# A change to a kernel

A Trainium2 kernel in raw Bass. Each change is traced through the code before it is run; then its result is given, and at the end why.

## The inputs

From the reference program:

~~~python
kernel_name = 'mk_conv_seq_d1_conv_nchw256_r4_248427'
_drawn_inputs = setup_inputs
def setup_inputs(seed: int=0):
    np.random.seed(seed)
    _w = jnp.asarray
    def _rec_inputs():
        import jax
        import jax.numpy as jnp
        _gk = jax.random.key(seed)
        x = 7.22e-05 + 1 * jax.random.normal(jax.random.fold_in(_gk, 1), (8, 64, 16, 16), jnp.float32)
        return x
    x = _rec_inputs()
    def _L0_conv_setup():
        import jax, jax.numpy as jnp
        import numpy as np
        EPS = 1e-05
        GROUPS = 32
        def group_norm(x, w, b):
            B, C, H, W = x.shape
            g = GROUPS
            xr = x.reshape(B, g, C // g, H * W)
            mean = xr.mean(axis=(2, 3), keepdims=True)
            var = xr.var(axis=(2, 3), keepdims=True)
            h = ((xr - mean) / jnp.sqrt(var + EPS)).reshape(B, C, H, W)
            return h * w[None, :, None, None] + b[None, :, None, None]
        key = jax.random.key(seed)
        ks = jax.random.split(key, 7)
        B, C, H, W = (8, 64, 16, 16)
        d = C // 8
        x = jax.random.normal(ks[0], (B, C, H, W), dtype=jnp.float32)
        norm_w = 1.0 + 0.1 * jax.random.normal(ks[1], (C,), dtype=jnp.float32)
        norm_b = 0.1 * jax.random.normal(ks[2], (C,), dtype=jnp.float32)
        s = 1.0 / np.sqrt(C)
        Wq = jax.random.normal(ks[3], (d, C), dtype=jnp.float32) * s
        Wk = jax.random.normal(ks[4], (d, C), dtype=jnp.float32) * s
        Wv = jax.random.normal(ks[5], (C, C), dtype=jnp.float32) * s
        Wproj = jax.random.normal(ks[6], (C, C), dtype=jnp.float32) * s
        gamma = jnp.full((1,), 0.5, dtype=jnp.float32)
        return {'x': x, 'norm_w': norm_w, 'norm_b': norm_b, 'Wq': Wq, 'Wk': Wk, 'Wv': Wv, 'Wproj': Wproj, 'gamma': gamma}
    _L0_conv_all = _L0_conv_setup()
    _L0_conv_in = {k: v for k, v in _L0_conv_all.items() if k in ('norm_w', 'norm_b', 'Wq', 'Wk', 'Wv', 'Wproj', 'gamma')}
    del _L0_conv_all
    return {'x': x, 'L0_conv_norm_w': _L0_conv_in['norm_w'], 'L0_conv_norm_b': _L0_conv_in['norm_b'], 'L0_conv_Wq': _L0_conv_in['Wq'], 'L0_conv_Wk': _L0_conv_in['Wk'], 'L0_conv_Wv': _L0_conv_in['Wv'], 'L0_conv_Wproj': _L0_conv_in['Wproj'], 'L0_conv_gamma': _L0_conv_in['gamma']}
def setup_inputs(seed=0):
    import zlib
    import numpy as np
    out = dict(_drawn_inputs(seed))
    spreads = {}
    factors = {'L0_conv_norm_w': 2.878}
    for name, (base, spread) in spreads.items():
        noise = np.random.default_rng([zlib.crc32(name.encode()), seed]).standard_normal(out[name].shape)
        drawn = base * np.exp(spread * noise) if base else spread * noise
        out[name] = jnp.asarray(drawn.astype(out[name].dtype))
    for name, factor in factors.items():
        out[name] = (out[name] * factor).astype(out[name].dtype)
    return out
~~~

## The kernel

This version passes the check below.

~~~python
from contextlib import ExitStack
import concourse.bass as bass
from concourse import mybir
ALU = mybir.AluOpType
ACT = mybir.ActivationFunctionType
AX_X = mybir.AxisListType.X
F32 = mybir.dt.float32
F32R = mybir.dt.float32r
BF16 = mybir.dt.bfloat16
B, C, HH, WW = 8, 64, 16, 16
N = HH * WW
GROUPS = 32
CPG = C // GROUPS
D = C // 8
EPS = 1e-5
SCALE = float(D) ** -0.5
P = 128
PAIRS = B // 2
QUADS = B // 4
PARTS = 4
ROWS = PARTS * D
NH = N // P
NORM_W, NORM_B, GAMMA, QMASK, KMASK = range(5)
WQ = KMASK + 1
WK = WQ + 2 * ROWS
WV = WK + 2 * ROWS
WPROJ = WV + P
PACK_COLS = WPROJ + P
WARM = (3968, 640, 1536, 512, 1024)
def build_attention(nc, x, pack, out):
    x_pairs = x.rearrange("(j s) c n -> j (s c) n", s=2)
    out_pairs = out.rearrange("(j s) c n -> j (s c) n", s=2)
    with ExitStack() as ctx:
        def sb(name, shape, dt=F32):
            return ctx.enter_context(nc.sbuf_tensor(name, shape, dt))
        def bank(name):
            return ctx.enter_context(nc.psum_tensor(name, [P, 512], F32))
        def sem(name):
            return ctx.enter_context(nc.semaphore(name))
        X = sb("X", [P, PAIRS, N])
        par = sb("par", [P, PACK_COLS])
        zeros = sb("zeros", [P, 512], BF16)
        neg_half_g = sb("neg_half_g", [P, P])
        ident = sb("ident", [P, P])
        exponent = sb("exponent", [P, 2])
        warm_exp = sb("warm_exp", [P, 1])
        stats = sb("stats", [P, PAIRS, 6])
        mv = sb("mv", [P, PAIRS, 2])
        dev = sb("dev", [P, PAIRS])
        dev2 = sb("dev2", [P, PAIRS])
        var = sb("var", [P, PAIRS])
        negm_w = sb("negm_w", [P, PAIRS])
        rstd = sb("rstd", [P, PAIRS])
        mul = sb("mul", [P, PAIRS])
        add = sb("add", [P, PAIRS])
        H = sb("H", [P, PAIRS, N])
        WU = sb("WU", [P, P])
        QKhi = sb("QKhi", [P, QUADS, 2 * N], F32R)
        Qs = sb("Qs", [P, QUADS, N], F32R)
        Ks = sb("Ks", [P, QUADS, N], F32R)
        WQS = sb("WQS", [P, 2 * ROWS])
        U = sb("U", [P, PAIRS, NH, P])
        negmax = sb("negmax", [P, B, NH])
        den = sb("den", [P, B, NH])
        rec = sb("rec", [P, B, NH])
        E = sb("E", [P, B, NH, N])
        A = sb("A", [P, B, NH, N])
        AT = sb("AT", [P, B, NH, N])
        Y = sb("Y", [P, PAIRS, N])
        bank_t = [bank("t0"), bank("t1")]
        bank_q, bank_k = bank_t
        bank_s = [bank(f"s{i}") for i in range(4)]
        bank_u = bank("bank_u")
        bank_o = bank("bank_o")
        bank_gn = [bank_s[3], bank_s[2]]
        bank_m = bank_o
        last = PAIRS - 1
        outputs = [(p, slice(0, N), (bank_o, bank_u)[p % 2]) for p in range(last)]
        outputs += [(last, slice(0, P), bank_u), (last, slice(P, N), bank_o)]
        x_in = [sem(f"x_in{j}") for j in range(PAIRS)]
        par_in = sem("par_in")
        zeros_set, neg_g_set, ident_set = sem("zeros_set"), sem("neg_g_set"), sem("ident_set")
        exponent_set, wq_scaled, pool_chain = sem("exponent_set"), sem("wq_scaled"), sem("pool_chain")
        stats_done, mv_done, group_stats = sem("stats_done"), sem("mv_done"), sem("group_stats")
        dev_done, dev2_done, var_done, negm_w_done = sem("dev_done"), sem("dev2_done"), sem("var_done"), sem("negm_w_done")
        rstd_done, mul_done, add_done = sem("rstd_done"), sem("mul_done"), sem("add_done")
        h_dve, h_act = sem("h_dve"), sem("h_act")
        wu_ready, wu_kept = sem("wu_ready"), sem("wu_kept")
        qk_ready, qk_high, qk_stacked = sem("qk_ready"), sem("qk_high"), sem("qk_stacked")
        u_ready, u_kept = sem("u_ready"), sem("u_kept")
        s_ready, max_done, exp_done = sem("s_ready"), sem("max_done"), sem("exp_done")
        rec_done, normed = sem("rec_done"), sem("normed")
        turned, at_even, at_odd = sem("turned"), sem("at_even"), sem("at_odd")
        pv_ready = sem("pv_ready")
        y_done, y_out = sem("y_done"), sem("y_out")
        block = ctx.enter_context(nc.Block())
        @block.sync
        def _(sp):
            for j in (0, 2):
                sp.dma_start(X[:, j, :], x_pairs[j]).then_inc(x_in[j], 16)
            for j in range(last):
                sp.wait_ge(y_done, j + 1)
                sp.dma_start(out_pairs[j], Y[:, j, :]).then_inc(y_out, 16)
            for h in range(NH):
                tokens = slice(h * P, (h + 1) * P)
                sp.wait_ge(y_done, PAIRS + h)
                sp.dma_start(out_pairs[last][:, tokens], Y[:, last, tokens]).then_inc(y_out, 16)
            sp.wait_ge(y_out, 16 * (last + NH))
        @block.gpsimd
        def _(pool):
            nc.gpsimd.memset(ident[:], 0.0).then_inc(pool_chain, 1)
            nc.gpsimd.memset(neg_half_g[:], -1.0 / CPG).then_inc(pool_chain, 1)
            pool.wait_ge(pool_chain, 1)
            nc.gpsimd.affine_select(out=ident[:], in_=ident[:], compare_op=ALU.not_equal, fill=1.0, base=0,
                                    pattern=[[-1, P]], channel_multiplier=1).then_inc(ident_set, 1)
            blocks = neg_half_g[:].rearrange("p (g c) -> p g c", c=CPG)
            pool.wait_ge(pool_chain, 2)
            nc.gpsimd.affine_select(out=blocks, in_=blocks, compare_op=ALU.is_ge, fill=0.0, base=0,
                                    pattern=[[-CPG, P // CPG], [0, CPG]], channel_multiplier=1).then_inc(pool_chain, 1)
            pool.wait_ge(pool_chain, 3)
            nc.gpsimd.affine_select(out=blocks, in_=blocks, compare_op=ALU.is_ge, fill=0.0, base=CPG - 1,
                                    pattern=[[CPG, P // CPG], [0, CPG]], channel_multiplier=-1).then_inc(neg_g_set, 1)
            nc.gpsimd.memset(exponent[:], -0.5).then_inc(exponent_set, 1)
            pool.wait_ge(par_in, 16)
            nc.gpsimd.tensor_scalar(WQS[:], par[:, WQ:WQ + 2 * ROWS], SCALE, None, ALU.mult).then_inc(wq_scaled, 1)
            pool.wait_ge(exponent_set, 1)
            for q in range(QUADS):
                two = slice(2 * q, 2 * q + 2)
                pool.wait_ge(var_done, q + 1)
                nc.gpsimd.tensor_tensor(rstd[:, two], var[:, two], exponent[:], ALU.pow).then_inc(rstd_done, 1)
        @block.scalar
        def _(act):
            for j in (1, 3):
                act.dma_start(X[:, j, :], x_pairs[j]).then_inc(x_in[j], 16)
            act.dma_start(par[:], pack).then_inc(par_in, 16)
            act.wait_ge(zeros_set, 1)
            nc.scalar.activation(warm_exp[:], zeros[:, 0:1], ACT.Exp)
            def keep_high(q, t):
                act.wait_ge(qk_ready, 2 * q + t + 1)
                nc.scalar.copy(QKhi[:, q, t * N:(t + 1) * N], (bank_q, bank_k)[t][:, 0:N]).then_inc(qk_high, 1)
            def norm_odd(q):
                j = 2 * q + 1
                act.wait_ge(mul_done, q + 1)
                act.wait_ge(add_done, 2 * q + 1)
                act.wait_ge(x_in[j], 16)
                nc.scalar.activation(H[:, j, :], X[:, j, :], ACT.Identity, bias=add[:, j:j + 1],
                                     scale=mul[:, j:j + 1]).then_inc(h_act, 1)
            def keep_u(q):
                act.wait_ge(u_ready, q + 1)
                nc.scalar.copy(U[:, 2 * q:2 * q + 2, :, :].rearrange("p j h c -> p (j h c)"), bank_u[:]).then_inc(u_kept, 1)
            def exps(b):
                act.wait_ge(max_done, b + 1)
                for h in range(NH):
                    nc.scalar.activation(E[:, b, h, :], bank_s[b % 4][:, h * N:(h + 1) * N], ACT.Exp,
                                         bias=negmax[:, b, h:h + 1], accum_out=den[:, b, h:h + 1]).then_inc(exp_done, 1)
            def keep_turned(b):
                act.wait_ge(turned, b + 1)
                nc.scalar.copy(AT[:, b, :, :].rearrange("p m n -> p (m n)"),
                               bank_t[b % 2][:]).then_inc((at_even, at_odd)[b % 2], 1)
            def keep_wu():
                act.wait_ge(wu_ready, 1)
                nc.scalar.activation(WU[:], bank_m[:, 0:P], ACT.Copy,
                                     scale=par[:, GAMMA:GAMMA + 1]).then_inc(wu_kept, 1)
            norm_odd(0)
            keep_wu()
            norm_odd(1)
            keep_high(0, 0)
            keep_high(0, 1)
            keep_u(0)
            keep_high(1, 0)
            exps(0)
            keep_high(1, 1)
            exps(1)
            keep_u(1)
            for b in range(2, B):
                exps(b)
                keep_turned(b - 2)
            keep_turned(B - 2)
        @block.vector
        def _(dve):
            nc.vector.memset(zeros[:], 0.0).then_inc(zeros_set, 1)
            def channel_stats(q):
                for j in (2 * q, 2 * q + 1):
                    dve.wait_ge(x_in[j], 16)
                    nc.vector.bn_stats(stats[:, j, :], X[:, j, :]).then_inc(stats_done, 1)
                for j in (2 * q, 2 * q + 1):
                    dve.wait_ge(stats_done, j + 1)
                    nc.vector.bn_aggr(mv[:, j, :], stats[:, j, :]).then_inc(mv_done, 1)
            def group_var(q):
                two = slice(2 * q, 2 * q + 2)
                dve.wait_ge(group_stats, q + 1)
                neg = bank_gn[q][:, 0:4].rearrange("p (j t) -> p t j", t=2)
                nc.vector.tensor_tensor(dev[:, two], neg[:, 0, :], mv[:, two, 0], ALU.add).then_inc(dev_done, 1)
                dve.wait_ge(dev_done, q + 1)
                nc.vector.tensor_tensor(dev2[:, two], dev[:, two], dev[:, two], ALU.mult).then_inc(dev2_done, 1)
                dve.wait_ge(dev2_done, q + 1)
                nc.vector.scalar_tensor_tensor(out=var[:, two], in0=dev2[:, two], scalar=EPS, in1=neg[:, 1, :],
                                               op0=ALU.add, op1=ALU.subtract).then_inc(var_done, 1)
                if q == 0:
                    dve.wait_ge(par_in, 16)
                nc.vector.tensor_scalar(negm_w[:, two], neg[:, 0, :], par[:, NORM_W:NORM_W + 1], None,
                                        ALU.mult).then_inc(negm_w_done, 1)
            def affine(q):
                j = 2 * q
                dve.wait_ge(rstd_done, q + 1)
                nc.vector.tensor_scalar(mul[:, j:j + 2], rstd[:, j:j + 2], par[:, NORM_W:NORM_W + 1], None,
                                        ALU.mult).then_inc(mul_done, 1)
                dve.wait_ge(negm_w_done, q + 1)
                for i in (1, 0):
                    nc.vector.tensor_scalar(add[:, j + i:j + i + 1], negm_w[:, j + i:j + i + 1],
                                            rstd[:, j + i:j + i + 1], par[:, NORM_B:NORM_B + 1], ALU.mult,
                                            ALU.add).then_inc(add_done, 1)
                dve.wait_ge(mul_done, q + 1)
                dve.wait_ge(add_done, 2 * q + 2)
                nc.vector.tensor_scalar(H[:, j, :], X[:, j, :], mul[:, j:j + 1], add[:, j:j + 1], ALU.mult,
                                        ALU.add).then_inc(h_dve, 1)
            def stack(q):
                for t, (dst, src, mask) in enumerate(((Qs, bank_q, QMASK), (Ks, bank_k, KMASK))):
                    dve.wait_ge(qk_high, 2 * q + t + 1)
                    nc.vector.scalar_tensor_tensor(out=dst[:, q, :], in0=QKhi[:, q, t * N:(t + 1) * N].bitcast(F32),
                                                   scalar=par[:, mask:mask + 1], in1=src[:, 0:N],
                                                   op0=ALU.mult, op1=ALU.add).then_inc(qk_stacked, 1)
            def row_max(b):
                dve.wait_ge(s_ready, b + 1)
                nc.vector.tensor_reduce(negmax[:, b, :], bank_s[b % 4][:].rearrange("p (h m) -> p h m", h=NH),
                                        AX_X, ALU.max, negate=True).then_inc(max_done, 1)
            def reciprocal(b):
                dve.wait_ge(exp_done, NH * (b + 1))
                nc.vector.reciprocal(rec[:, b, :], den[:, b, :]).then_inc(rec_done, 1)
            def normalize(b):
                dve.wait_ge(rec_done, b + 1)
                for h in range(NH):
                    nc.vector.tensor_scalar(A[:, b, h, :], E[:, b, h, :], rec[:, b, h:h + 1], None,
                                            ALU.mult).then_inc(normed, 1)
            def keep_turned(b):
                dve.wait_ge(turned, b + 1)
                nc.vector.tensor_copy(AT[:, b, :, :].rearrange("p m n -> p (m n)"), bank_t[b % 2][:]).then_inc(at_odd, 1)
            def residual(n):
                p, tokens, bank = outputs[n]
                dve.wait_ge(pv_ready, n + 1)
                nc.vector.tensor_tensor(Y[:, p, tokens], bank[:, tokens], X[:, p, tokens],
                                        ALU.add).then_inc(y_done, 1)
            channel_stats(0)
            channel_stats(1)
            group_var(0)
            group_var(1)
            affine(0)
            affine(1)
            stack(0)
            row_max(0)
            row_max(1)
            stack(1)
            for b in range(B):
                reciprocal(b)
                if b + 2 < B:
                    row_max(b + 2)
                normalize(b)
                if b % 2 == 1 and b >= 5:
                    residual(b // 2 - 2)
            residual(last - 1)
            keep_turned(B - 1)
            for h in range(NH):
                residual(last + h)
        @block.tensor
        def _(pe):
            pe.wait_ge(zeros_set, 1)
            def keep_warm(stage, bank):
                left = WARM[stage]
                while left > 0:
                    n = min(left, 512)
                    nc.tensor.matmul(bank[:, 0:n], zeros[:, 0:P], zeros[:, 0:n], start=True, stop=True)
                    left -= n
            def weights_u():
                pe.wait_ge(par_in, 16)
                nc.tensor.matmul(bank_m[:, 0:P], par[:, WV:WV + P], par[:, WPROJ:WPROJ + P], start=True,
                                 stop=True).then_inc(wu_ready, 1)
            def group_stats_of(q):
                if q == 0:
                    pe.wait_ge(neg_g_set, 1)
                pe.wait_ge(mv_done, 2 * q + 2)
                nc.tensor.matmul(bank_gn[q][:, 0:4], neg_half_g[:],
                                 mv[:, 2 * q:2 * q + 2, :].rearrange("p j t -> p (j t)"), start=True,
                                 stop=True).then_inc(group_stats, 1)
            def project_qk(q):
                if q == 0:
                    pe.wait_ge(wq_scaled, 1)
                pe.wait_ge(h_dve, q + 1)
                pe.wait_ge(h_act, q + 1)
                if q >= 1:
                    pe.wait_ge(qk_stacked, 2 * q)
                for dst, w in ((bank_q, WQS[:]), (bank_k, par[:, WK:WK + 2 * ROWS])):
                    for i, j in enumerate((2 * q, 2 * q + 1)):
                        mm = nc.tensor.matmul(dst[2 * ROWS * i:2 * ROWS * (i + 1), 0:N], w, H[:, j, :], start=True, stop=True)
                    mm.then_inc(qk_ready, 1)
            def project_u(q):
                if q == 0:
                    pe.wait_ge(wu_kept, 1)
                else:
                    pe.wait_ge(u_kept, q)
                for i, j in enumerate((2 * q, 2 * q + 1)):
                    for h in range(NH):
                        k = (i * NH + h) * P
                        mm = nc.tensor.matmul(bank_u[:, k:k + P], H[:, j, h * P:(h + 1) * P], WU[:], start=True,
                                              stop=True)
                mm.then_inc(u_ready, 1)
            def scores_by_query(p):
                if p % 2 == 0:
                    pe.wait_ge(qk_stacked, p + 2)
                for b in (2 * p, 2 * p + 1):
                    if p >= 2:
                        pe.wait_ge(exp_done, NH * (b - 3))
                    r = ROWS * (b % 4)
                    for h in range(NH):
                        mm = nc.tensor.matmul(bank_s[b % 4][:, h * N:(h + 1) * N],
                                              Qs[r:r + ROWS, b // 4, h * P:(h + 1) * P], Ks[r:r + ROWS, b // 4, :],
                                              start=True, stop=True)
                    mm.then_inc(s_ready, 1)
            def turn_attention(b):
                if b == 0:
                    pe.wait_ge(ident_set, 1)
                    pe.wait_ge(qk_stacked, 2 * QUADS)
                if b >= 2:
                    pe.wait_ge((at_even, at_odd)[b % 2], b // 2)
                for h in range(NH):
                    pe.wait_ge(normed, NH * b + h + 1)
                    for m in range(NH):
                        mm = nc.tensor.transpose(bank_t[b % 2][:, m * N + h * P:m * N + (h + 1) * P],
                                                 A[:, b, h, m * P:(m + 1) * P], ident[:])
                mm.then_inc(turned, 1)
            def weigh_values(n):
                p, tokens, bank = outputs[n]
                pe.wait_ge(at_even, p + 1)
                pe.wait_ge(at_odd, p + 1)
                if p % 2 == 0:
                    pe.wait_ge(u_kept, p // 2 + 1)
                if n == 0:
                    pe.wait_ge(wu_kept, 1)
                if n == 1:
                    pe.wait_ge(u_kept, QUADS)
                if n >= 2:
                    pe.wait_ge(y_done, n - 1)
                for m in range(NH):
                    for i in range(2):
                        mm = nc.tensor.matmul(bank[i * C:(i + 1) * C, tokens], U[:, p, m, i * C:(i + 1) * C],
                                              AT[:, 2 * p + i, m, tokens], start=(m == 0), stop=(m == NH - 1))
                mm.then_inc(pv_ready, 1)
            keep_warm(0, bank_s[0])
            group_stats_of(0)
            keep_warm(1, bank_s[0])
            group_stats_of(1)
            keep_warm(2, bank_s[0])
            weights_u()
            project_qk(0)
            project_u(0)
            keep_warm(3, bank_s[0])
            scores_by_query(0)
            project_qk(1)
            project_u(1)
            scores_by_query(1)
            for p in range(PAIRS):
                if p + 2 < PAIRS:
                    scores_by_query(p + 2)
                turn_attention(2 * p)
                if p >= 1:
                    weigh_values(p - 1)
                turn_attention(2 * p + 1)
            for h in range(NH):
                weigh_values(last + h)
def pack_parameters(norm_w, norm_b, Wq, Wk, Wv, Wproj, gamma, np):
    pack = np.zeros((P, PACK_COLS), np.float32)
    part = (np.arange(P) % ROWS) // D
    pack[:, QMASK] = np.where(part >= 2, -1.0, 0.0)
    pack[:, KMASK] = np.where(part % 2 == 1, -1.0, 0.0)
    for s in range(2):
        rows = slice(s * C, (s + 1) * C)
        pack[rows, NORM_W], pack[rows, NORM_B] = norm_w, norm_b
        for part in range(PARTS):
            k = s * ROWS + part * D
            pack[rows, WQ + k:WQ + k + D] = Wq.T
            pack[rows, WK + k:WK + k + D] = Wk.T
        pack[rows, WV + s * C:WV + (s + 1) * C] = Wv
        pack[rows, WPROJ + s * C:WPROJ + (s + 1) * C] = Wproj.T
    pack[:, GAMMA] = gamma[0]
    return pack
def kernel(x, L0_conv_norm_w, L0_conv_norm_b, L0_conv_Wq, L0_conv_Wk, L0_conv_Wv, L0_conv_Wproj, L0_conv_gamma):
    import numpy as np
    import concourse.bacc as bacc
    from concourse.bass_utils import run_bass_kernel_spmd
    x = np.ascontiguousarray(x).reshape(B, C, N)
    pack = pack_parameters(*(np.asarray(v) for v in (L0_conv_norm_w, L0_conv_norm_b, L0_conv_Wq, L0_conv_Wk,
                                                      L0_conv_Wv, L0_conv_Wproj, L0_conv_gamma)), np)
    nc = bacc.Bacc("TRN2", target_bir_lowering=False, num_devices=1)
    arrays = {"x_dram": x, "pack_dram": pack}
    args = [nc.dram_tensor(name, v.shape, F32, kind="ExternalInput").ap() for name, v in arrays.items()]
    out = nc.dram_tensor("out_dram", (B, C, N), F32, kind="ExternalOutput").ap()
    build_attention(nc, *args, out)
    got = run_bass_kernel_spmd(nc, [arrays], core_ids=[0])
    return got.results[0]["out_dram"].reshape(B, C, HH, WW)
~~~

## The check

Each version is built for the chip and then run in the instruction-level simulator with its race detector on. The run must end, and the outputs must be finite and agree with the reference within bounds. A version can fail by a data race, a semaphore race, a deadlock, NaN or inf, wrong values, a read of memory that it has not written, or a refusal by the build. The simulator fills memory that was never written with NaN and refuses most reads of bytes that still belong to an earlier tile.

## Change 1, to the kernel above

~~~diff
--- before.py
+++ after.py
@@ -27,6 +27,7 @@
 WPROJ = WV + P
 PACK_COLS = WPROJ + P
 WARM = (3968, 640, 1536, 512, 1024)
+COPIED_BY_DVE = (2, 5, 7)
 def build_attention(nc, x, pack, out):
     x_pairs = x.rearrange("(j s) c n -> j (s c) n", s=2)
     out_pairs = out.rearrange("(j s) c n -> j (s c) n", s=2)
@@ -64,8 +65,9 @@
         den = sb("den", [P, B, NH])
         rec = sb("rec", [P, B, NH])
         E = sb("E", [P, B, NH, N])
-        A = sb("A", [P, B, NH, N])
-        AT = sb("AT", [P, B, NH, N])
+        ET = sb("ET", [P, B, NH, N])
+        share = sb("share", [P, PAIRS, N])
+        O = sb("O", [P, PAIRS, N])
         Y = sb("Y", [P, PAIRS, N])
         bank_t = [bank("t0"), bank("t1")]
         bank_q, bank_k = bank_t
@@ -89,8 +91,8 @@
         qk_ready, qk_high, qk_stacked = sem("qk_ready"), sem("qk_high"), sem("qk_stacked")
         u_ready, u_kept = sem("u_ready"), sem("u_kept")
         s_ready, max_done, exp_done = sem("s_ready"), sem("max_done"), sem("exp_done")
-        rec_done, normed = sem("rec_done"), sem("normed")
-        turned, at_even, at_odd = sem("turned"), sem("at_even"), sem("at_odd")
+        rec_done, rec_turned, share_kept, scaled = sem("rec_done"), sem("rec_turned"), sem("share_kept"), sem("scaled")
+        turned, et_even, et_odd = sem("turned"), sem("et_even"), sem("et_odd")
         pv_ready = sem("pv_ready")
         y_done, y_out = sem("y_done"), sem("y_out")
         block = ctx.enter_context(nc.Block())
@@ -155,8 +157,11 @@
                                          bias=negmax[:, b, h:h + 1], accum_out=den[:, b, h:h + 1]).then_inc(exp_done, 1)
             def keep_turned(b):
                 act.wait_ge(turned, b + 1)
-                nc.scalar.copy(AT[:, b, :, :].rearrange("p m n -> p (m n)"),
-                               bank_t[b % 2][:]).then_inc((at_even, at_odd)[b % 2], 1)
+                nc.scalar.copy(ET[:, b, :, :].rearrange("p m n -> p (m n)"),
+                               bank_t[b % 2][:]).then_inc((et_even, et_odd)[b % 2], 1)
+            def keep_share(p):
+                act.wait_ge(rec_turned, p + 1)
+                nc.scalar.copy(share[:, p, :], outputs[p][2][:, N:2 * N]).then_inc(share_kept, 1)
             def keep_wu():
                 act.wait_ge(wu_ready, 1)
                 nc.scalar.activation(WU[:], bank_m[:, 0:P], ACT.Copy,
@@ -172,10 +177,13 @@
             keep_high(1, 1)
             exps(1)
             keep_u(1)
-            for b in range(2, B):
-                exps(b)
-                keep_turned(b - 2)
-            keep_turned(B - 2)
+            for b in range(B):
+                if b >= 1 and b + 1 < B:
+                    exps(b + 1)
+                if b % 2 == 1:
+                    keep_share(b // 2)
+                if b not in COPIED_BY_DVE:
+                    keep_turned(b)
         @block.vector
         def _(dve):
             nc.vector.memset(zeros[:], 0.0).then_inc(zeros_set, 1)
@@ -227,19 +235,18 @@
             def reciprocal(b):
                 dve.wait_ge(exp_done, NH * (b + 1))
                 nc.vector.reciprocal(rec[:, b, :], den[:, b, :]).then_inc(rec_done, 1)
-            def normalize(b):
-                dve.wait_ge(rec_done, b + 1)
-                for h in range(NH):
-                    nc.vector.tensor_scalar(A[:, b, h, :], E[:, b, h, :], rec[:, b, h:h + 1], None,
-                                            ALU.mult).then_inc(normed, 1)
             def keep_turned(b):
                 dve.wait_ge(turned, b + 1)
-                nc.vector.tensor_copy(AT[:, b, :, :].rearrange("p m n -> p (m n)"), bank_t[b % 2][:]).then_inc(at_odd, 1)
+                nc.vector.tensor_copy(ET[:, b, :, :].rearrange("p m n -> p (m n)"), bank_t[b % 2][:]).then_inc((et_even, et_odd)[b % 2], 1)
+            def scale_output(n):
+                p, tokens, bank = outputs[n]
+                dve.wait_ge(pv_ready, n + 1)
+                dve.wait_ge(share_kept, p + 1)
+                nc.vector.tensor_tensor(O[:, p, tokens], bank[:, tokens], share[:, p, tokens], ALU.mult).then_inc(scaled, 1)
             def residual(n):
                 p, tokens, bank = outputs[n]
-                dve.wait_ge(pv_ready, n + 1)
-                nc.vector.tensor_tensor(Y[:, p, tokens], bank[:, tokens], X[:, p, tokens],
-                                        ALU.add).then_inc(y_done, 1)
+                dve.wait_ge(scaled, n + 1)
+                nc.vector.tensor_tensor(Y[:, p, tokens], O[:, p, tokens], X[:, p, tokens], ALU.add).then_inc(y_done, 1)
             channel_stats(0)
             channel_stats(1)
             group_var(0)
@@ -251,14 +258,18 @@
             row_max(1)
             stack(1)
             for b in range(B):
-                reciprocal(b)
                 if b + 2 < B:
                     row_max(b + 2)
-                normalize(b)
-                if b % 2 == 1 and b >= 5:
+                reciprocal(b)
+                if b in COPIED_BY_DVE:
+                    keep_turned(b)
+                if b % 2 == 1 and b >= 3:
+                    scale_output(b // 2 - 1)
+                if b % 2 == 0 and b >= 4:
                     residual(b // 2 - 2)
             residual(last - 1)
-            keep_turned(B - 1)
+            for h in range(NH):
+                scale_output(last + h)
             for h in range(NH):
                 residual(last + h)
         @block.tensor
@@ -320,50 +331,50 @@
                     pe.wait_ge(ident_set, 1)
                     pe.wait_ge(qk_stacked, 2 * QUADS)
                 if b >= 2:
-                    pe.wait_ge((at_even, at_odd)[b % 2], b // 2)
+                    pe.wait_ge((et_even, et_odd)[b % 2], b // 2)
                 for h in range(NH):
-                    pe.wait_ge(normed, NH * b + h + 1)
+                    pe.wait_ge(exp_done, NH * b + h + 1)
                     for m in range(NH):
                         mm = nc.tensor.transpose(bank_t[b % 2][:, m * N + h * P:m * N + (h + 1) * P],
-                                                 A[:, b, h, m * P:(m + 1) * P], ident[:])
+                                                 E[:, b, h, m * P:(m + 1) * P], ident[:])
                 mm.then_inc(turned, 1)
             def weigh_values(n):
                 p, tokens, bank = outputs[n]
-                pe.wait_ge(at_even, p + 1)
-                pe.wait_ge(at_odd, p + 1)
+                pe.wait_ge(et_even, p + 1)
+                pe.wait_ge(et_odd, p + 1)
                 if p % 2 == 0:
                     pe.wait_ge(u_kept, p // 2 + 1)
-                if n == 0:
-                    pe.wait_ge(wu_kept, 1)
-                if n == 1:
-                    pe.wait_ge(u_kept, QUADS)
-                if n >= 2:
-                    pe.wait_ge(y_done, n - 1)
+                pe.wait_ge(share_kept, p + 1)
+                if n == last + 1:
+                    pe.wait_ge(scaled, last)
                 for m in range(NH):
                     for i in range(2):
                         mm = nc.tensor.matmul(bank[i * C:(i + 1) * C, tokens], U[:, p, m, i * C:(i + 1) * C],
-                                              AT[:, 2 * p + i, m, tokens], start=(m == 0), stop=(m == NH - 1))
+                                              ET[:, 2 * p + i, m, tokens], start=(m == 0), stop=(m == NH - 1))
                 mm.then_inc(pv_ready, 1)
-            keep_warm(0, bank_s[0])
-            group_stats_of(0)
-            keep_warm(1, bank_s[0])
-            group_stats_of(1)
-            keep_warm(2, bank_s[0])
-            weights_u()
-            project_qk(0)
-            project_u(0)
-            keep_warm(3, bank_s[0])
-            scores_by_query(0)
-            project_qk(1)
-            project_u(1)
-            scores_by_query(1)
+            def turn_reciprocals(p):
+                pe.wait_ge(rec_done, 2 * p + 2)
+                if p == 0:
+                    pe.wait_ge(wu_kept, 1)
+                if p == 1:
+                    pe.wait_ge(u_kept, QUADS)
+                if p >= 2:
+                    pe.wait_ge(scaled, p - 1)
+                for h in range(NH):
+                    for i in range(2):
+                        mm = nc.tensor.matmul(outputs[p][2][i * C:(i + 1) * C, N + h * P:N + (h + 1) * P],
+                                              rec[:, 2 * p + i, h:h + 1].to_broadcast([P, C]), ident[:], start=True,
+                                              stop=True)
+                mm.then_inc(rec_turned, 1)
+            turn_attention(0)
             for p in range(PAIRS):
+                turn_attention(2 * p + 1)
                 if p + 2 < PAIRS:
                     scores_by_query(p + 2)
-                turn_attention(2 * p)
-                if p >= 1:
-                    weigh_values(p - 1)
-                turn_attention(2 * p + 1)
+                turn_reciprocals(p)
+                if p < last:
+                    turn_attention(2 * p + 2)
+                    weigh_values(p)
             for h in range(NH):
                 weigh_values(last + h)
 def pack_parameters(norm_w, norm_b, Wq, Wk, Wv, Wproj, gamma, np):
~~~

### Trace

1. Hunks in order.
 - Constant `COPIED_BY_DVE = (2, 5, 7)` is added.
 - SBUF: `A` and `AT` go. `ET` `[P,B,NH,N]`, `share` `[P,PAIRS,N]` and `O` `[P,PAIRS,N]` come.
 - Semaphores: `normed`, `at_even`, `at_odd` go. `rec_turned`, `share_kept`, `scaled`, `et_even`, `et_odd` come.
 - ScalarE: `keep_turned` writes `ET`. `keep_share` reads columns 256 to 511 of an output bank. The tail loop is rewritten.
 - VectorE: `normalize` goes. `keep_turned` picks a semaphore by parity. `scale_output` is new, `residual` reads `O`, and the tail loop is rewritten.
 - TensorE: `turn_attention` reads `E` and waits on `exp_done`. `weigh_values` has new waits. `turn_reciprocals` is new. The thirteen calls from `keep_warm(0, bank_s[0])` to `scores_by_query(1)` carry minus signs, `turn_attention(0)` is added, and the pair loop is rewritten.

2. Space. A row of `[P,B,NH,N]` fp32 is 8*2*256*4 = 16384 bytes. Out go 32768 bytes. In come 16384 + 4096 + 4096 = 24576. The footprint shrinks, so this closes.

3. Copy semaphores. Even b on ScalarE: 0, 4, 6. Even b on VectorE: 2. Odd b on ScalarE: 1, 3. Odd b on VectorE: 5, 7. Can two engines' increments on `et_even` meet the same wait? The copy of b=2 needs `turned` >= 3, and `turn_attention(2)` first waits `et_even` >= 1. `turn_attention(4)` waits `et_even` >= 2 before the transposes that the ScalarE copy of b=4 needs. Each increment is therefore chained behind the previous one. For odd b, copy 5 needs `turn_attention(5)`, which waits `et_odd` >= 2, and copy 7 needs `et_odd` >= 3. The waits would order these increments if the instructions ran.

4. Output banks. `outputs` gives p=0 `bank_o`, p=1 `bank_u`, p=2 `bank_o`, n=3 `bank_u` and n=4 `bank_o`. `turn_reciprocals(0)` writes `bank_o[:, 256:512]` after `wu_kept` >= 1, and `turn_reciprocals(1)` writes `bank_u` after `u_kept` >= 2. `turn_reciprocals(2)` waits `scaled` >= 1, the last read of `bank_o` for p=0. `turn_reciprocals(3)` waits `scaled` >= 2 for `bank_u`. `weigh_values(4)` uses `bank_o` and waits `scaled` >= 3, which covers p=2. `weigh_values` waits `share_kept` >= p+1, so the ScalarE read is over before TensorE returns to that bank. The share columns for the last pair sit in `outputs[3][2]`, `bank_u`, copied to `share` before use.

5. Arithmetic of the reciprocals. The stationary operand is `rec` for one image and half broadcast to 64 columns, and the moving operand is `ident`. Output row c, column n is the sum over k of rec[k]*ident[k,n] = rec[n]. That places the reciprocal of query n on each channel row, so `O = bank * share` is the deferred normalisation. A zero-step stationary column is an ordinary element step within dim 1. The Trainium skill does not say whether the builder objects to a zero step there; nothing in its partition rule forbids it, since dim 0 still steps one row.

6. Removed block: who else issues those calls? The definitions remain: `keep_warm`, `weights_u`, `group_stats_of`, `project_qk`, `project_u`, `scores_by_query`. Is the removal perhaps compensated by added lines further down? In the hunk with header `-320,50 +331,50`, the minus lines number 1+1+1+2+6+1 in the two helpers, 13 calls and 4 loop lines, which is 29. The plus lines number 1+1+1+2+3+1 in the helpers, 14 for `turn_reciprocals`, 1 for `turn_attention(0)` and 5 in the loop, again 29. The header's equal lengths fit, so the hunk is complete. The only later call to one of those helpers is `scores_by_query(p + 2)`.

7. The TensorE stream after the change is then `pe.wait_ge(zeros_set, 1)`, followed by `turn_attention(0)`: `pe.wait_ge(ident_set, 1)` and `pe.wait_ge(qk_stacked, 2 * QUADS)`, a wait for 4. `ident_set` reaches 1 from GpSimd. `qk_stacked` is incremented only in `stack(q)`, on VectorE.

8. The VectorE stream: `zeros` memset, `channel_stats(0)`, `channel_stats(1)` (fed by the four input DMAs, so `mv_done` reaches 4), then `group_var(0)` with `dve.wait_ge(group_stats, q + 1)`, a wait for 1. The only line that increments `group_stats` is the matmul in `group_stats_of`: `stop=True).then_inc(group_stats, 1)`. That helper has no call left. `group_stats` stays 0, VectorE never reaches `stack(0)`, and `qk_stacked` stays 0.

9. Could another engine free it? GpSimd runs through `WQS` and stops at `pool.wait_ge(var_done, q + 1)`, whose increment is in `group_var(0)` behind the stuck wait. ScalarE does `warm_exp`, then `norm_odd(0)` stops at `act.wait_ge(mul_done, q + 1)`, an increment from `affine(0)` on VectorE. SyncE stops at `sp.wait_ge(y_done, j + 1)` with j=0, and `y_done` comes from `residual`. All five streams stand still with `group_stats`=0, `qk_stacked`=0, `var_done`=0, `mul_done`=0, `y_done`=0.

10. Other lost increments: `wu_ready` (from `weights_u`), `qk_ready` (from `project_qk`), `u_ready` (from `project_u`) and the first four of `s_ready` (from `scores_by_query(0)` and `(1)`). Their waits, in `keep_wu`, `keep_high`, `keep_u` and `row_max(0)`, would each stop too if the first stall were absent.

11. Does a race or an unwritten read come before the stall? The work executed is memsets, `affine_select` on `ident` and `neg_half_g` with their `pool_chain` waits, the input DMAs, `bn_stats`/`bn_aggr` behind `x_in` and `stats_done`, the `WQS` scaling behind `par_in`, and the warm exponential behind `zeros_set`. None of it is altered, and each access has its wait in front of it. No matmul executes at all, so no PSUM bank is written or read.

12. Weighing. The redesign of steps 3 to 5 is coherent, with a small doubt about how the builder takes the broadcast stationary operand. The missing prologue calls are certain on every schedule: `dve.wait_ge(group_stats, 1)` has no producer, and TensorE itself waits for a value behind it. The forecast is a hang right after the channel statistics, with TensorE held at `qk_stacked` >= 4.

Verdict before the run: it deadlocks (chance of passing: 2 in 100).

### Result

The version deadlocked.

~~~text
DeadlockException: Deadlock detected!
simulate(): machine quiescent with 18 timeline(s) still parked — deadlock:
  core 0 I-176: parked on SemWait { wait: SyncWait { sync_type: semaphore, id: 113, ant_name: Some("group_stats"), wait_mode: sem_ge_imm, wait_value: Some(1), wait_reg: None }, receive_overhead_ns: 7 }
  core 0 I-282: parked on SemWait { wait: SyncWait { sync_type: semaphore, id: 127, ant_name: Some("qk_stacked"), wait_mode: sem_ge_imm, wait_value: Some(4), wait_reg: None }, receive_overhead_ns: 12 }
  core 0 I-55: parked on SemWait { wait: SyncWait { sync_type: semaphore, id: 141, ant_name: Some("y_done"), wait_mode: sem_ge_imm, wait_value: Some(1), wait_reg: None }, receive_overhead_ns: 0 }
[cut]
~~~

## Trying a fix

Steps 6 to 8 found it: `group_stats` >= 1 has no producer, so `qk_stacked` >= 4 and `y_done` >= 1 stay parked. The repair must supply all thirteen deleted prologue calls, in their old order, before `turn_attention(0)`; later producers in step 10 need them too.

~~~diff
--- before.py
+++ after.py
@@ -367,4 +367,17 @@
                                               stop=True)
                 mm.then_inc(rec_turned, 1)
+            keep_warm(0, bank_s[0])
+            group_stats_of(0)
+            keep_warm(1, bank_s[0])
+            group_stats_of(1)
+            keep_warm(2, bank_s[0])
+            weights_u()
+            project_qk(0)
+            project_u(0)
+            keep_warm(3, bank_s[0])
+            scores_by_query(0)
+            project_qk(1)
+            project_u(1)
+            scores_by_query(1)
             turn_attention(0)
             for p in range(PAIRS):
~~~

The prologue again produces `group_stats`, `wu_ready`, `qk_ready`, `u_ready` and four `s_ready` increments. Following the new loops shows no cycle: `turn_reciprocals(2)` and `(3)` need `scaled` 1 and 2, both reachable, and `weigh_values(4)` needs 3. Reciprocals finish in each bank before its accumulation starts. The main risk is the hitherto unexecuted redesign, above all the `to_broadcast` stationary operand; it built once, so the risk is small. Chance of passing: 90 in 100.

The patched version passed the check.

The run confirms that restoring the prologue clears the deadlock; the patched version was not run on a chip. The patch cures the fault and gives up no part of the redesign. "must supply all thirteen" is too strong: the four `keep_warm` calls feed no semaphore, so the waits need the other nine. No version that leaves out only those four was run. The code shows no other place that needs mending.

## Why change 1 failed

The deciding rule comes from the code: a wait for at least a count needs increments that some stream really issues, and a helper that is defined but never called issues none. Before the change, the TensorE prologue protected these lines by running ahead of the pair loop. A chip would hang too, since the Trainium skill's page on debugging hangs lists unsatisfiable semaphore waits as a cause. That is not run on hardware.

The trace in hindsight. The forecast of the trace was right. Step 8 decided it, with the one line that increments `group_stats` and a helper that "has no call left". Step 6 made that firm by counting 29 minus lines and 29 plus lines against the header's equal lengths, and the recount agrees. Steps 7, 8 and 9 predicted the waits that the message prints: `qk_stacked` >= 4, `group_stats` >= 1 and `y_done` >= 1.

The patched version settles the doubt of step 5 for the build and the simulator: the `to_broadcast([P, C])` stationary operand is accepted and the outputs agree. It also bears out steps 3 and 4 in the simulator, since the semaphore chains on `et_even` and `et_odd` and the reuse of `bank_o` and `bank_u` raised no race there. No chip run shows any of this.

To carry over. When a change rewrites any part of an engine's stream in raw Bass, look for helpers that are defined but no longer called. For each deleted call, find the waits, on any engine, that its `then_inc` was feeding, and check that enough increments are still issued for them.
